# A change to a kernel

A Trainium2 kernel in raw Bass. Each change is traced through the code before it is run; then its result is given, and at the end why.

## The inputs

The reference program's inputs, by name, type and shape:

~~~text
L0_attn_x: float32 [1, 4096, 256]
L0_attn_W_in: float32 [4384, 256]
L0_attn_b_in: float32 [4384]
L0_attn_conv_w: float32 [2304, 4]
L0_attn_dt_bias: float32 [32]
L0_attn_A_log: float32 [32]
L0_attn_D: float32 [32]
L0_attn_norm_w: float32 [2048]
L0_attn_W_out: float32 [256, 2048]
L0_attn_b_out: float32 [256]
L0_ffn_w_gate: float32 [16, 256]
L0_ffn_w1_e: float32 [16, 128, 256]
L0_ffn_w3_e: float32 [16, 128, 256]
L0_ffn_w2_e: float32 [16, 256, 128]
L0_ffn_w1_s: float32 [256, 256]
L0_ffn_w3_s: float32 [256, 256]
L0_ffn_w2_s: float32 [256, 256]
L1_attn_Wq: float32 [256, 256]
L1_attn_gq: float32 [256]
L1_attn_bq: float32 [256]
L1_attn_Wk: float32 [256, 256]
L1_attn_gk: float32 [256]
L1_attn_bk: float32 [256]
L1_attn_Wv: float32 [256, 256]
L1_attn_gv: float32 [256]
L1_attn_bv: float32 [256]
L1_attn_Wp: float32 [256, 256]
L1_attn_bp: float32 [256]
L1_ffn_Wg: float32 [8, 256]
L1_ffn_W1: float32 [8, 512, 256]
L1_ffn_W2: float32 [8, 512, 256]
L1_ffn_W3: float32 [8, 256, 512]
~~~

## The kernel

This version passes the check below. Parts that the changes do not touch are left out, as marked.

~~~python
import numpy as np
import concourse.bass as bass
from concourse import mybir
from contextlib import ExitStack
F32 = mybir.dt.float32
I32 = mybir.dt.int32
ALU = mybir.AluOpType
ACT = mybir.ActivationFunctionType
AX = mybir.AxisListType
ds = bass.ds
P = 128
S, D = 4096, 256
T = S // P
KD = D // P
# ... lines 15 to 18 left out
H, HP, N = 32, 64, 128
INTER = H * HP
CH = INTER // P
CC = CH + 2
TAPS = 4
TB = 2
BLK = TB * P
NB = S // BLK
NQ = 4
HQ = H // NQ
CQ = CH // NQ
GW = HQ * HP
# ... lines 31 to 64 left out
def reached(eng, sem, step, ring=0, per=1):
# ... lines 66 to 74 left out
        self.eng, self.sem, self.count = eng, sem, 0
# ... lines 76 to 81 left out
def middle(ap, n):
    return ap.unsqueeze(1).to_broadcast([ap.shape[0], n, ap.shape[1]])
def tokens(dram, t, n=1):
    return dram.rearrange("(t p) d -> p t d", p=P)[:, ds(t, n), :]
# ... lines 86 to 106 left out
def constants(nc, top, sem):
    sb = lambda n, s, d=F32: top.enter_context(nc.sbuf_tensor(n, s, d))
    k = {
        "ident": sb("ident", [P, P]),
        "upto": sb("upto", [P, P]),
        "before": sb("before", [P, P]),
        "ones": sb("ones", [P, P]),
    }
    zeroed, built = sem("const_zeroed"), sem("const_built")
    with nc.Block() as block:
        @block.gpsimd
        def _(pool):
            nc.gpsimd.memset(k["ident"][:], 0.0).then_inc(zeroed, 1)
            nc.gpsimd.memset(k["upto"][:], 1.0).then_inc(zeroed, 1)
            nc.gpsimd.memset(k["before"][:], 1.0).then_inc(zeroed, 1)
            nc.gpsimd.memset(k["ones"][:], 1.0).then_inc(zeroed, 1)
            pool.wait_ge(zeroed, 4)
            for name, op, fill in (("ident", ALU.not_equal, 1.0), ("upto", ALU.is_ge, 0.0),
# ... lines 125 to 129 left out
def norm_phase(nc, sem, tag, k, xs, x_dram, xnT, rows, w_small, small, ns, loads, stats=None, blank=None):
# ... lines 131 to 133 left out
    with ctx:
        known = stats is not None
# ... lines 136 to 146 left out
        with nc.Block() as block:
            @block.sync
            def _(sp):
                if x_dram is not None:
# ... lines 151 to 154 left out
                def step(s):
                    g = s.back(1)
                    if g.inside(NG):
                        reached(sp, s_xn, g)
                        sp.dma_start(tokens(rows, g.n * BIG, BIG), xn[:, g.slot(4)]).then_inc(s_row[g.slot(4)], 16)
# ... lines 160 to 163 left out
            def _(dve):
                if not known:
                    for n in range(4):
                        dve.wait_ge(s_x[n], 16)
                        for i in range(n * T // 16, (n + 1) * T // 16):
                            for u in range(4):
                                one = lambda a: a[:, ds(i * 4 + u, 1), :].rearrange("p a s -> p (a s)")
# ... lines 171 to 183 left out
                def step(s):
                    if s.inside(NG):
                        reached(dve, s_t, s, 4)
                        landed(dve, s_row, s, 4)
                        for u in range(BIG):
                            t = s.n * BIG + u
                            one = lambda a: a[:, ds(t, 1)]
                            ins = nc.vector.tensor_scalar(xn[:, s.slot(4), u, :],
                                                          xs[:, ds(t, 1), :].rearrange("p a d -> p (a d)"),
# ... lines 193 to 195 left out
                    if q.inside(NG):
                        reached(dve, s_q, q)
                        nc.vector.tensor_copy(small[:, ds(q.n * BIG, BIG), :],
# ... lines 199 to 201 left out
            def _(act):
# ... lines 203 to 206 left out
                def step(s):
                    g = s.back(1)
                    if g.inside(NG):
                        reached(act, s_t, g)
                        for c in range(KD):
                            ins = nc.scalar.activation(xnT[:, c, ds(g.n * GT, GT)], t_ps[g.slot(2)][c][:], ACT.Copy)
                        ins.then_inc(s_tc, 1)
                    p = s.back(2)
                    if p.inside(NG):
                        reached(act, s_q, p, 2)
                        reached(act, s_p, p)
                        nc.scalar.activation(proj[:, p.slot(2), :], p_ps[:], ACT.Copy).then_inc(s_pc, 1)
                pipeline(NG, 3, step)
            @block.tensor
            def _(pe):
                def step(s):
                    if s.inside(NG):
                        reached(pe, s_tc, s, 2)
                        reached(pe, s_xn, s)
                        for u in range(BIG):
                            for c in range(KD):
                                ins = nc.tensor.transpose(t_ps[s.slot(2)][c][:, u * P:(u + 1) * P],
                                                          xn[:, s.slot(4), u, c * P:(c + 1) * P], k["ident"][:])
                        ins.then_inc(s_t, 1)
                    p = s.back(2)
                    if p.inside(NG):
                        reached(pe, s_pc, p, 1)
                        reached(pe, s_tc, p)
                        for c in range(KD):
                            ins = nc.tensor.matmul(p_ps[:], w_small[:, c, :], xnT[:, c, ds(p.n * GT, GT)],
# ... lines 237 to 239 left out
                    if q.inside(NG):
                        reached(pe, s_qc, q, 1)
                        reached(pe, s_pc, q)
                        for u in range(BIG):
                            ins = nc.tensor.transpose(q_ps[:, u * P:(u + 1) * P],
                                                      proj[:, q.slot(2), u * P:(u + 1) * P], k["ident"][:])
                        ins.then_inc(s_q, 1)
                pipeline(NG, 3, step)
def route_phase(nc, sem, tag, k, small, e_n, k_n, nt, groups, posi, pay, etab, table=None, extra=None, s_blank=None):
# ... lines 249 to 251 left out
    with ctx:
# ... lines 253 to 258 left out
        onesT = k["ones"][:, 0:T]
        first_row = SPARE if table is None else 0
# ... lines 261 to 269 left out
        if table is not None:
# ... lines 271 to 277 left out
        with nc.Block() as block:
            @block.scalar
            def _(act):
                if groups:
                    nc.scalar.activation(sc[:], small[:, :, 0:e_n], ACT.Sigmoid).then_inc(s_sc, 1)
                else:
                    nc.scalar.activation(sc[:], small[:, :, 0:e_n], ACT.Copy).then_inc(s_sc, 1)
# ... lines 285 to 289 left out
            def _(pe):
                pe.wait_ge(s_sel, 1)
                nc.tensor.matmul(within[:, 0:W], k["before"][:], sel[:].rearrange("p t e -> p (t e)"),
                                 start=True, stop=True)
                nc.tensor.matmul(totals[:, 0:W], k["ones"][:], sel[:].rearrange("p t e -> p (t e)"),
# ... lines 295 to 298 left out
            def _(pool):
# ... lines 300 to 304 left out
                if table is not None:
# ... lines 306 to 312 left out
            def _(sp):
                if table is not None:
# ... lines 315 to 321 left out
            def _(dve):
                link = Chain(dve, s_ch)
                v = nc.vector
                def ranks(dst, src, n, buf):
                    for e in range(n):
                        one = src[:, :, e:e + 1]
                        if e + 1 < n:
                            ins = v.tensor_tensor(buf[:, :, e + 1:, e], one.to_broadcast([P, T, n - 1 - e]), src[:, :, e + 1:], ALU.is_ge)
                        if e:
                            ins = v.tensor_tensor(buf[:, :, :e, e], one.to_broadcast([P, T, e]), src[:, :, :e], ALU.is_gt)
# ... lines 332 to 353 left out
                if extra:
                    extra["middle"](dve)
# ... lines 356 to 377 left out
                link(v.tensor_tensor_scan(endt[:], k["ones"][:, 0:e_n], ntf[:], 0.0, ALU.mult, ALU.add))
# ... lines 379 to 381 left out
                link(v.scalar_tensor_tensor(pos[:], middle(base[:], T), float(P), pos[:], ALU.mult, ALU.add))
# ... lines 383 to 389 left out
                if table is not None:
# ... lines 391 to 393 left out
                if table is not None:
# ... lines 395 to 398 left out
                link(v.tensor_tensor(ecmp[:], middle(endt[0:1, :], nt), bcast(jf[:], e_n), ALU.is_le))
# ... lines 400 to 408 left out
def decay_work(nc, ctx, sem, k, small, bias_dt, a_log, dt, tabs, acum_dram, eacum_dram, w_out, norm_col, s_weights, big):
# ... lines 410 to 418 left out
    s_u, s_e, s_ch, s_adt, s_sum, s_rows, s_rowc, s_k, s_exp, s_st, s_ch2, s_den, s_rec, s_rowe = (sem("dt_" + n) for n in (
        "u", "exp", "chain", "adt", "sums", "rows", "rows_kept", "diff", "exps", "stored", "tabs_chain", "denominator", "reciprocal", "rows_exped"))
# ... lines 421 to 424 left out
    def gpsimd(pool):
# ... lines 426 to 430 left out
        link(v.tensor_tensor(u[:], small[:, :, E0:SM0], middle(bias_dt[:, 0, :], T), ALU.add))
# ... lines 432 to 437 left out
    def middle_of_vector(dve):
# ... lines 439 to 451 left out
        link(v.scalar_tensor_tensor(u[:], dt[:], -1.0, middle(ea[:], T), ALU.mult, ALU.mult))
# ... lines 453 to 464 left out
    def scalar(act):
# ... lines 466 to 469 left out
        for g in range(T // BIG):
            act.wait_ge(s_rows, g + 1)
            nc.scalar.activation(rowsT[:, g, :], row_ps[g % 2][:, 0:P], ACT.Copy).then_inc(s_rowc, 1)
# ... lines 473 to 475 left out
        for c in range(CH):
            nc.scalar.activation(w_out[:, c, :], w_out[:, c, :], ACT.Copy, scale=norm_col[:, c:c + 1])
# ... lines 478 to 480 left out
    def tensor(pe):
        pe.wait_ge(s_adt, 1)
        flat = u[:].rearrange("p t h -> p (t h)")
        for n in range(2):
            nc.tensor.matmul(sum_ps[n][:], k["upto"][:], flat[:, n * cols:(n + 1) * cols], start=True, stop=True)
            ins = nc.tensor.matmul(tot_ps[n][:], k["ones"][:], flat[:, n * cols:(n + 1) * cols], start=True, stop=True)
        ins.then_inc(s_sum, 1)
        for g in range(T // BIG):
            if g >= 2:
                pe.wait_ge(s_rowc, g - 1)
            nc.tensor.matmul(row_ps[g % 2][:, 0:P], flat[:, g * P:(g + 1) * P], k["upto"][:],
# ... lines 492 to 509 left out
    return {"gpsimd": gpsimd, "middle": middle_of_vector, "vector": vector, "scalar": scalar, "tensor": tensor, "sync": sync}
class Events:
    def __init__(self, sem, per, base=0):
        self.sem, self.per, self.base = sem, per, base
    def wait(self, eng, i, n):
        value = i * self.per + n + self.base
        if value > 0:
            eng.wait_ge(self.sem, value)
DEPTH = 2
def slots(body):
    for n in range(NB * NQ + DEPTH):
        def at(lag):
            i, q = divmod(n - lag, NQ)
            return (i, q) if 0 <= i < NB else None
        body(at(0), at(1), at(2))
def ssd_phase(nc, sem, k, xpad, w_proj, w_out, bias, conv, d_col, dt, tabs, acum_dram, eacum_dram, ss, mo_dram,
              rows, posi, pay, by_slot):
    ctx = ExitStack()
    sb = lambda n, s, d=F32: ctx.enter_context(nc.sbuf_tensor("m_" + n, s, d))
    OLD = TAPS - 1
    PW = BLK + OLD
    with ctx:
        cv = sb("cv", [P, 6, BLK])
        hT = sb("hT", [P, CC, BLK])
        cT = sb("cT", [P, BLK])
        gT = sb("gT", [P, 2 * CQ, BLK])
        hdt = sb("hdt", [P, 2, TB, GW])
        btok = sb("btok", [P, TB, N])
        ta = sb("ta", [P, TB, H])
        tb = sb("tb", [P, TB, 2, H])
        gm = sb("gm", [P, TB, P])
# ... lines 541 to 545 left out
        sq = sb("sq", [P, 2, CQ, P])
        sqacc = sb("sqacc", [P, TB, CQ, P])
        sqf = sb("sqf", [P, TB, P])
        bsum, wsum = sb("bsum", [P, CC]), sb("wsum", [P, OLD, CC])
        early = sb("early", [P, OLD, CC])
        mo = sb("mo", [P, TB, D])
        xrow = sb("xrow", [P, TB, K0, RW])
        bank = lambda n: ctx.enter_context(nc.psum_tensor("m_" + n, [P, GT], F32))
        hp, gp, up, tr, out_ps = [bank("hp0"), bank("hp1")], bank("gp"), bank("up"), bank("tr"), bank("out")
        yt = [bank("yt0"), bank("yt1")]
        ev = lambda name, per, base=0: Events(sem("m_" + name), per, base)
        conv_of = lambda c: c + 2 if c < CH else c - CH
        chunk_of = lambda n: n - 2 if n >= 2 else CH + n
        hproj, heva, tapped = ev("h_projected", CC), ev("h_kept", CC), ev("tapped", CC * OLD)
        silued = ev("silued", CC // 2)
        gproj, gkept = ev("g_projected", CH), ev("g_kept", CH)
        turned, turn_kept = ev("turned", CC), ev("turn_kept", CC)
        ta_done, tb_done, c_copied = ev("sums_copied", 1), ev("decays_copied", 1), ev("c_copied", 1)
        exped, mixed, scaled = ev("exped", STEPS), ev("mixed", STEPS), ev("c_scaled", STEPS)
        off, upd, diag = ev("off_done", STEPS), ev("update_done", STEPS), ev("diag_done", STEPS)
        y3d, gated = ev("y3_done", STEPS), ev("gated", STEPS)
        grown, hddd, aged = ev("state_grown", STEPS), ev("hdd_done", STEPS), ev("state_aged", STEPS)
        squared, summed = ev("squared", STEPS), ev("squares_summed", STEPS - TB)
        outd, mok = ev("out_done", STEPS), ev("mo_kept", 1)
        ss_done, ss_kept, folded = ev("ss_done", 1), ev("ss_kept", 1), ev("squares_folded", 2 * TB)
        s_ar = [sem(f"m_rows_loaded{n}") for n in range(4)]
        s_er = [sem(f"m_decay_rows_loaded{n}") for n in range(TB)]
        s_mo = sem("m_mo_stored")
        s_scat = [sem.lasting(f"m_scattered{n}") for n in range(TB)]
        s_row = [sem(f"m_token_rows{n}") for n in range(TB)]
        s_bias, s_init, s_dve = (sem("m_" + n) for n in ("tap_bias", "init", "bias_chain"))
        rows_e = eacum_dram.rearrange("t h l -> t (h l)")
        def fresh(q):
            first = [0, 1] if q == 0 else []
            own = [conv_of(q * CQ + c) for c in range(CQ)]
            soon = first + own[:2]
            return soon + [None] * (4 - len(soon)), own[2:]
        with nc.Block() as block:
            @block.sync
            def _(sp):
                def token_rows(i, t):
                    if i:
                        sp.wait_ge(s_scat[t], i * (K0 * 16))
                    row = tokens(rows, i * TB + t)
                    sp.dma_start(xrow[:, t, :, 0:D], row.to_broadcast([P, K0, D])).then_inc(s_row[t], 16)
                    sp.dma_start(xrow[:, t, :, D:RW].bitcast(I32), pay[:, i * TB + t]).then_inc(s_row[t], 16)
                def body(w, u, v):
                    if not w:
                        return
                    i, q = w
                    if i == 0 and q == 0:
                        token_rows(0, 0)
                    if q == 1:
                        token_rows(i, 1)
                    if q == NQ - 1 and i + 1 < NB:
                        token_rows(i + 1, 0)
                    for t in range(TB):
                        s = q * TB + t
                        diag.wait(sp, i, s - 3)
                        src = acum_dram[ds(i * TB + t, 1), q].rearrange("a b h l -> (a b) (h l)")
                        sp.dma_start(ar[:, s % 4].rearrange("p h l -> p (h l)"),
                                     src.unsqueeze(1).to_broadcast([VB, VW, HQ * P])).then_inc(s_ar[s % 4], 16)
                    for t in range(TB):
                        s = q * TB + t
                        off.wait(sp, i, s - 1)
                        src = rows_e[ds(i * TB + t, 1), q * HQ * P:(q + 1) * HQ * P]
                        sp.dma_start(er[:, t].rearrange("p h l -> p (h l)"),
                                     src.rearrange("a n -> (a n)").partition_broadcast(P)).then_inc(s_er[t], 16)
                sp.sem_inc(s_mo, 16)
                slots(body)
                sp.wait_ge(s_mo, NB * 16 + 16)
            @block.gpsimd
            def _(pool):
# ... lines 619 to 621 left out
                def scale(i, q, t):
# ... lines 623 to 625 left out
                    g.tensor_tensor(er[:, t], er[:, t], middle(cT[:, t * P:(t + 1) * P], HQ), ALU.mult).then_inc(scaled.sem, 1)
                def weigh(i, q, t):
                    s = q * TB + t
                    turn_kept.wait(pool, i, 2 + (q + 1) * CQ)
                    tb_done.wait(pool, i, 1)
                    upd.wait(pool, i, s - 1)
                    g.tensor_tensor(hdd[:, s % 2].rearrange("p (h c) -> p h c", c=HP),
                                    hdt[:, q % 2, t].rearrange("p (h c) -> p h c", c=HP),
                                    bcast(tb[:, t, 0, q * HQ:(q + 1) * HQ], HP), ALU.mult).then_inc(hddd.sem, 1)
                def age(i, q, t):
# ... lines 636 to 638 left out
                    sv = state[:, q * GW:(q + 1) * GW].rearrange("p (h c) -> p h c", c=HP)
                    g.tensor_tensor(sv, sv, bcast(tb[:, t, 1, q * HQ:(q + 1) * HQ], HP), ALU.mult).then_inc(aged.sem, 1)
# ... lines 641 to 647 left out
                def fold_squares(i, t):
                    summed.wait(pool, i, STEPS - 2 * TB + t + 1)
                    half = sqacc[:, t, 0:CQ // 2]
                    g.tensor_tensor(half, half, sqacc[:, t, CQ // 2:CQ], ALU.add).then_inc(folded.sem, 1)
                    folded.wait(pool, i, 2 * t + 1)
                    ss_done.wait(pool, i, 0)
                    g.tensor_tensor(sqf[:, t], sqacc[:, t, 0], sqacc[:, t, 1], ALU.add).then_inc(folded.sem, 1)
# ... lines 655 to 681 left out
                for t in range(TB):
                    pool.wait_ge(s_scat[t], NB * K0 * 16)
            @block.scalar
            def _(act):
                a = nc.scalar.activation
                act.wait_ge(s_bias, 1)
                def first_tap(i, n):
                    c = chunk_of(n)
                    hproj.wait(act, i, n + 1)
                    silued.wait(act, i, n // 2 - 2)
                    a(cv[:, n % 6, :], hp[n % 2][:, OLD:PW], ACT.Identity, bias=bsum[:, c:c + 1],
                      scale=conv[:, c, OLD:TAPS]).then_inc(heva.sem, 1)
                def silu(i, q, pair):
                    n = pair * 2
                    tapped.wait(act, i, (n + 2) * OLD)
                    if pair:
                        y3d.wait(act, i, (q + 1) * TB - STEPS)
                    else:
                        turned.wait(act, i, 2 - CC)
                        c_copied.wait(act, i, 0)
                    a(hT[:, n:n + 2, :], cv[:, n % 6:n % 6 + 2, :], ACT.Silu).then_inc(silued.sem, 1)
                def gate(i, q, c):
                    gproj.wait(act, i, q * CQ + c + 1)
                    outd.wait(act, i, (q - 1) * TB)
                    squared.wait(act, i, (q - 1) * TB)
                    cc = q * CQ + c
                    a(gT[:, q % 2 * CQ + c, :], gp[:, 0:BLK], ACT.Silu, bias=bias[:, cc:cc + 1]).then_inc(gkept.sem, 1)
                def square(i, q, t):
                    s = q * TB + t
                    gated.wait(act, i, s + 1)
                    src = gT[:, q % 2 * CQ:(q % 2 + 1) * CQ, t * P:(t + 1) * P]
                    if q:
                        summed.wait(act, i, s - 3)
                        a(sq[:, s % 2], src, ACT.Square).then_inc(squared.sem, 1)
                    else:
                        folded.wait(act, i, 0)
                        a(sqacc[:, t], src, ACT.Square).then_inc(squared.sem, 1)
                def exps(i, q, t):
                    s = q * TB + t
                    act.wait_ge(s_ar[s % 4], (i * 2 + s // 4) * 16 + 16)
                    ta_done.wait(act, i, 1)
                    for h in range(HQ):
                        row = ar[:, s % 4, h, :]
                        ins = a(row, row, ACT.Exp, bias=ta[:, t, q * HQ + h:q * HQ + h + 1])
                    ins.then_inc(exped.sem, 1)
                def body(w, u, v):
                    soon, late = fresh(w[1]) if w else ([None] * 4, [])
                    if u:
# ... lines 730 to 732 left out
                    for c in range(CQ):
# ... lines 734 to 736 left out
                                silu(*u, u[1] * 2 + 2)
                        if soon[c] is not None:
                            first_tap(w[0], soon[c])
                        if c == 1 and v:
                            square(*v, 1)
                    for t in range(TB):
                        if w:
                            exps(*w, t)
                            first_tap(w[0], late[t])
                    if v and v[1] == NQ - 1:
                        i = v[0]
                        outd.wait(act, i, STEPS)
                        act.wait_ge(s_mo, i * 16 + 16)
                        a(mo[:].rearrange("p t d -> p (t d)"), out_ps[:], ACT.Copy).then_inc(mok.sem, 1)
                        mok.wait(act, i, 1)
                        act.dma_start(tokens(mo_dram, i * TB, TB), mo[:]).then_inc(s_mo, 16)
                    if u:
                        square(*u, 0)
                    if v and v[1] == NQ - 1:
                        i = v[0]
                        ss_done.wait(act, i, 1)
                        a(ss[:, ds(i * TB, TB)], tr[:, BLK:BLK + TB], ACT.Copy).then_inc(ss_kept.sem, 1)
                slots(body)
            @block.vector
            def _(dve):
                v_ = nc.vector
                link = Chain(dve, s_dve)
                b, w_ = bias[:, CH:CH + CC], lambda j: conv[:, :, j]
                link(v_.tensor_tensor(wsum[:, 0, :], w_(0), w_(1), ALU.add))
                link(v_.tensor_tensor(wsum[:, 1, :], wsum[:, 0, :], w_(2), ALU.add))
                link(v_.tensor_tensor(wsum[:, 2, :], wsum[:, 1, :], w_(3), ALU.add))
                link(v_.tensor_tensor(early[:, 0, :], b, wsum[:, 1, :], ALU.mult))
                link(v_.tensor_tensor(early[:, 1, :], b, wsum[:, 0, :], ALU.mult))
                link(v_.tensor_tensor(early[:, 2, :], b, w_(0), ALU.mult))
                link(v_.tensor_tensor(bsum[:], b, wsum[:, 2, :], ALU.mult))
                dve.sem_inc(s_bias, 1)
                def taps(i, n, between=None):
                    c = chunk_of(n)
                    heva.wait(dve, i, n + 1)
                    o = cv[:, n % 6, :]
                    if i == 0:
                        fix = v_.tensor_tensor(o[:, 0:OLD], o[:, 0:OLD], early[:, :, c], ALU.subtract)
                        link(fix)
                    for j in range(OLD):
                        if j:
                            tapped.wait(dve, i, n * OLD + j)
                        v_.scalar_tensor_tensor(o, hp[n % 2][:, j:j + BLK], conv[:, c, j:j + 1], o,
                                                ALU.mult, ALU.add).then_inc(tapped.sem, 1)
                        if j == 0 and between:
                            between()
                def mix(i, q, t):
                    s = q * TB + t
                    exped.wait(dve, i, s + 1)
                    turn_kept.wait(dve, i, 1)
                    v_.scalar_tensor_tensor(ar[:, s % 4], ar[:, s % 4], 3.0e38, middle(gm[:, t, :], HQ),
                                            ALU.min, ALU.mult).then_inc(mixed.sem, 1)
                def keep(i, q, c):
                    cc = q * CQ + c
                    turned.wait(dve, i, cc + 3)
                    diag.wait(dve, i, (q - 1) * TB)
                    hddd.wait(dve, i, (q - 1) * TB)
                    v_.tensor_tensor(hdt[:, q % 2, :, c * P:(c + 1) * P].rearrange("p t (h d) -> p t h d", d=HP),
                                     tr[:, 0:BLK].rearrange("p (t h d) -> p t h d", t=TB, d=HP),
                                     dt[:, ds(i * TB, TB), 2 * cc:2 * cc + 2].unsqueeze(3)
                                     .to_broadcast([P, TB, 2, HP]), ALU.mult).then_inc(turn_kept.sem, 1)
                def grow(i, q, t):
                    s = q * TB + t
                    upd.wait(dve, i, s + 1)
                    aged.wait(dve, i, s + 1)
                    cols = slice(q * GW, (q + 1) * GW)
                    v_.tensor_tensor(state[:, cols], state[:, cols], up[:], ALU.add).then_inc(grown.sem, 1)
                def finish(i, q, t):
                    s = q * TB + t
                    diag.wait(dve, i, s + 1)
                    gated.wait(dve, i, s)
                    for c in range(CQ):
                        cc, cols = q * CQ + c, slice(c * P, (c + 1) * P)
                        ins = v_.scalar_tensor_tensor(y1[:, cols], hT[:, conv_of(cc), t * P:(t + 1) * P],
                                                      d_col[:, cc:cc + 1], yt[s % 2][:, cols], ALU.mult, ALU.add)
                    ins.then_inc(y3d.sem, 1)
                    y3d.wait(dve, i, s + 1)
                    gkept.wait(dve, i, (q + 1) * CQ)
                    gg = gT[:, q % 2 * CQ:(q % 2 + 1) * CQ, t * P:(t + 1) * P]
                    v_.tensor_tensor(gg, gg, y1[:].rearrange("p (c l) -> p c l", l=P), ALU.mult).then_inc(gated.sem, 1)
                def body(w, u, v):
                    soon, late = fresh(w[1]) if w else ([None] * 4, [])
                    if w and w[1] == 0:
                        exped.wait(dve, w[0], 0)
                        v_.tensor_copy(ta[:], tabs[:, ds(w[0] * TB, TB), 0, :]).then_inc(ta_done.sem, 1)
                    if u and u[1] == 0:
                        i = u[0]
                        silued.wait(dve, i, 1)
                        scaled.wait(dve, i, 0)
                        v_.tensor_copy(cT[:], hT[:, 1, :]).then_inc(c_copied.sem, 1)
                        hddd.wait(dve, i, 0)
                        aged.wait(dve, i, 0)
                        v_.tensor_copy(tb[:], tabs[:, ds(i * TB, TB), 1:3, :]).then_inc(tb_done.sem, 1)
                        src = tr[:, 0:BLK].rearrange("p (t c) -> p t c", t=TB)
                        turned.wait(dve, i, 1)
                        v_.tensor_tensor(gm[:], src, middle(k["upto"][:], TB), ALU.mult).then_inc(turn_kept.sem, 1)
                        turned.wait(dve, i, 2)
                        upd.wait(dve, i, 0)
                        v_.tensor_copy(btok[:], src).then_inc(turn_kept.sem, 1)
                    if u:
                        mix(*u, 0)
                        mix(*u, 1)
                    for c in range(CQ):
                        if u:
                            keep(*u, c)
                        if soon[c] is not None:
                            taps(w[0], soon[c])
                    if w:
                        taps(w[0], late[0], (lambda: grow(*u, 0)) if u else None)
                    elif u:
                        grow(*u, 0)
                    if u:
                        finish(*u, 0)
                    if w:
                        taps(w[0], late[1])
                    if u:
                        grow(*u, 1)
                        finish(*u, 1)
                slots(body)
            @block.tensor
            def _(pe):
                mm = nc.tensor.matmul
                def project(i, n):
                    tapped.wait(pe, i, (n - 1) * OLD)
                    col = (CH + chunk_of(n)) * P
                    for kd in range(KD):
                        ins = mm(hp[n % 2][:, 0:PW], w_proj[:, kd, col:col + P], xpad[:, kd, ds(i * BLK, PW)],
                                 start=kd == 0, stop=kd == KD - 1)
                    ins.then_inc(hproj.sem, 1)
                def project_gate(i, q, c):
                    cc = q * CQ + c
                    gkept.wait(pe, i, cc)
                    for kd in range(KD):
                        ins = mm(gp[:, 0:BLK], w_proj[:, kd, cc * P:(cc + 1) * P], xpad[:, kd, ds(i * BLK + OLD, BLK)],
                                 start=kd == 0, stop=kd == KD - 1)
                    ins.then_inc(gproj.sem, 1)
                def turn(i, n):
                    turn_kept.wait(pe, i, n)
                    silued.wait(pe, i, n // 2 + 1 if n >= 2 else 1)
                    for t in range(TB):
                        rows = slice(t * P, (t + 1) * P)
                        if n == 0:
                            ins = mm(tr[:, rows], hT[:, 0, rows], hT[:, 1, rows], start=True, stop=True)
                        else:
                            ins = nc.tensor.transpose(tr[:, rows], hT[:, 0 if n == 1 else n, rows], k["ident"][:])
                    ins.then_inc(turned.sem, 1)
                def from_state(i, q, t):
                    s = q * TB + t
                    scaled.wait(pe, i, s + 1)
                    grown.wait(pe, i, s)
                    y3d.wait(pe, i, s - 1)
                    for h in range(HQ):
                        hc, c = (q * HQ + h) * HP, h // 2
                        half = slice(h % 2 * HP, (h % 2 + 1) * HP)
                        ins = mm(yt[s % 2][half, c * P:(c + 1) * P], state[:, hc:hc + HP], er[:, t, h, :],
                                 start=h < 2, stop=False, skip_group_check=True)
                    ins.then_inc(off.sem, 1)
                def update(i, q, t):
                    s = q * TB + t
                    hddd.wait(pe, i, s + 1)
                    grown.wait(pe, i, s)
                    mm(up[:], btok[:, t, :], hdd[:, s % 2], start=True, stop=True).then_inc(upd.sem, 1)
                def inside(i, q, t):
                    s = q * TB + t
                    mixed.wait(pe, i, s + 1)
                    for h in range(HQ):
                        c = h // 2
                        half = slice(h % 2 * HP, (h % 2 + 1) * HP)
                        ins = mm(yt[s % 2][half, c * P:(c + 1) * P], hdt[:, q % 2, t, h * HP:(h + 1) * HP], ar[:, s % 4, h, :],
                                 start=False, stop=True, skip_group_check=True)
                    ins.then_inc(diag.sem, 1)
                def project_out(i, q, t):
                    s = q * TB + t
                    gated.wait(pe, i, s + 1)
                    if s == 0:
                        mok.wait(pe, i, 0)
                    for c in range(CQ):
                        cc = q * CQ + c
                        ins = mm(out_ps[:, t * D:(t + 1) * D], gT[:, q % 2 * CQ + c, t * P:(t + 1) * P], w_out[:, cc, :],
                                 start=s == 0 and c == 0, stop=cc == CH - 1, skip_group_check=True)
                    ins.then_inc(outd.sem, 1)
                def add_up(i):
                    folded.wait(pe, i, 2 * TB)
                    turn_kept.wait(pe, i + 1 if i + 1 < NB else i, 2 + CQ if i + 1 < NB else CC)
                    ss_kept.wait(pe, i, 0)
                    for t in range(TB):
                        ins = mm(tr[:, BLK + t:BLK + t + 1], sqf[:, t, :], k["ones"][:, 0:1], start=True, stop=True)
                    ins.then_inc(ss_done.sem, 1)
                def body(w, u, v):
                    soon, late = fresh(w[1]) if w else ([None] * 4, [])
                    if u and u[1] == 0:
                        turn(u[0], 0)
                    for c in range(CQ):
                        if u:
                            project_gate(*u, c)
                            if u[1] == 0 and c == 0:
                                turn(u[0], 1)
                        if soon[c] is not None:
                            project(w[0], soon[c])
                        if u:
                            if u[1] == 1 and c == 0:
                                ss_kept.wait(pe, u[0], 0)
                            turn(u[0], 2 + u[1] * CQ + c)
                    if u:
                        from_state(*u, 0)
                    if w:
                        project(w[0], late[0])
                    if u:
                        update(*u, 0)
                        inside(*u, 0)
                    if w:
                        project(w[0], late[1])
                    if v:
                        project_out(*v, 1)
                    if u:
                        from_state(*u, 1)
                        update(*u, 1)
                        inside(*u, 1)
                    if v and v[1] == NQ - 1:
                        add_up(v[0])
                    if u:
                        project_out(*u, 0)
                slots(body)
# ... lines 964 to 968 left out
def expert_phase(nc, sem, tag, k, rows, table, by_slot, etab, wup, wdown, e_n, f, nt, y_dram, load):
# ... lines 970 to 974 left out
    with ctx:
        sorted_rows = by_slot is not None
# ... lines 977 to 1000 left out
        with nc.Block() as block:
# ... lines 1002 to 1030 left out
            def _(pool):
                def gather(n):
# ... lines 1033 to 1037 left out
                    pool.indirect_dma_start(xg[:, n % XR, :], None, rows,
# ... lines 1039 to 1062 left out
            def _(act):
                def step(s):
                    a = s.back(1)
                    if a.inside(nt):
                        reached(act, s_up, a)
                        reached(act, s_hid, a, 2)
                        nc.scalar.activation(sil[:, a.slot(2), :], u_ps[a.slot(2)][0][:, 0:f], ACT.Silu).then_inc(s_sil, 1)
                    b = s.back(2)
                    if b.inside(nt):
                        reached(act, s_ht, b)
                        reached(act, s_dn, b, 2)
                        nc.scalar.activation(hidT[:, b.slot(2), :], h_ps[:, 0:f], ACT.Copy).then_inc(s_hk, 1)
# ... lines 1075 to 1098 left out
            def _(pe):
                held = {}
                def expert(s):
                    if s.n not in held:
                        held[s.n] = pe.value_load(etab[0:1, ds(s.n, 1)], min_val=0, max_val=e_n - 1)
                    return held[s.n]
                def step(s):
                    if s.inside(nt):
                        reached(pe, s_xk, s, 1)
                        landed(pe, s_xg, s)
                        for c in range(KD):
                            ins = nc.tensor.transpose(x_ps[:, c * P:(c + 1) * P], xg[:, s.slot(XR), c * P:(c + 1) * P], k["ident"][:])
                        ins.then_inc(s_xt, 1)
                    a = s.back(1)
                    if a.inside(nt):
# ... lines 1114 to 1117 left out
                        for b in range(UB):
                            width = 2 * f // UB
                            for c in range(KD):
                                ins = nc.tensor.matmul(u_ps[a.slot(2)][b][:, 0:width], xgT[:, a.slot(2), c, :],
                                                       wup[:, c, ds(e * (2 * f) + b * width, width)],
# ... lines 1123 to 1125 left out
                    if b.inside(nt):
                        reached(pe, s_hk, b, 1)
                        reached(pe, s_hid, b)
                        for c in range(FC):
                            ins = nc.tensor.transpose(h_ps[:, c * P:(c + 1) * P], hid[:, b.slot(2), c * P:(c + 1) * P], k["ident"][:])
                        ins.then_inc(s_ht, 1)
                    d = s.back(3)
                    if d.inside(nt):
# ... lines 1134 to 1136 left out
                        for c in range(FC):
                            ins = nc.tensor.matmul(d_ps[d.slot(2)][:, 0:D], hidT[:, d.slot(2), c * P:(c + 1) * P],
                                                   wdown[:, ds(e * (FC * D) + c * D, D)], start=c == 0, stop=c == FC - 1)
                        ins.then_inc(s_dn, 1)
                pipeline(nt, 3, step)
def join_phase(nc, sem, xs, x_dram, mo_dram, ss, b_out, xnT, w13s, w2s, y_dram, stats):
# ... lines 1143 to 1147 left out
    with ctx:
# ... lines 1149 to 1159 left out
        with nc.Block() as block:
# ... lines 1161 to 1185 left out
            def _(act):
                act.wait_ge(s_v, 1)
                nc.scalar.activation(rs[:], ss[:], ACT.Sqrt).then_inc(s_std, 1)
                for g in range(0, NG):
                    for c in range(FSC):
                        act.wait_ge(s_up, g * FSC + c + 1)
                        act.wait_ge(s_hs, g * FSC + 1)
                        nc.scalar.activation(sil[:, c, :], h1[c][:], ACT.Silu).then_inc(s_sil, 1)
            @block.vector
            def _(dve):
# ... lines 1196 to 1198 left out
                v.tensor_scalar(ss[:], ss[:], 1.0 / INTER, SSD_EPS, ALU.mult, ALU.add).then_inc(s_v, 1)
                dve.wait_ge(s_std, 1)
                v.reciprocal(ss[:], rs[:]).then_inc(s_rs, 1)
                dve.wait_ge(s_rs, 1)
                for g2 in range(0, NG // 2):
                    for gg in range(2):
# ... lines 1205 to 1210 left out
                        for u in range(BIG):
# ... lines 1212 to 1216 left out
                            v.scalar_tensor_tensor(a, mr[:, u, :], ss[:, ds(t, 1)], xr[:, u, :],
# ... lines 1218 to 1225 left out
                            v.tensor_tensor(xs[:, ds(t, 1), :], acc[:, r:r + 1, :],
                                            d_ps[u][:, 0:D].unsqueeze(1), ALU.add).then_inc(s_dk, 1)
                            dve.wait_ge(s_dk, t + 1 + BIG)
                            v.bn_stats(stats[:, ds(t, 1), :].rearrange("p a s -> p (a s)"),
                                       xs[:, ds(t, 1), :].rearrange("p a d -> p (a d)"))
            @block.tensor
            def _(pe):
                pe.sem_inc(s_dn, 2 * BIG)
                def up(g):
                    for c in range(FSC):
                        pe.wait_ge(s_hs, g * FSC + 1)
                        for bank, off in ((h1[c], 0), (h3[c], FS)):
                            for kd in range(KD):
                                ins = nc.tensor.matmul(bank[:], w13s[:, kd, off + c * P:off + (c + 1) * P],
                                                       xnT[:, kd, ds(g * GT, GT)], start=kd == 0, stop=kd == KD - 1)
# ... lines 1241 to 1257 left out
def attn_phase(nc, sem, k, xs, xnT, w_qkv, w_p, bn_g, bn_b, bp, s_weights, n_weights, posi, pay, table):
# ... lines 1259 to 1262 left out
    with ctx:
# ... lines 1264 to 1271 left out
        bank = [ctx.enter_context(nc.psum_tensor(f"a_bank{n}", [P, GT], F32)) for n in range(8)]
# ... lines 1273 to 1278 left out
        with nc.Block() as block:
            @block.gpsimd
            def _(pool):
# ... lines 1282 to 1288 left out
                nc.gpsimd.tensor_tensor(xs[:], xs[:], middle(bp[:], T), ALU.add).then_inc(s_bp, 1)
# ... lines 1290 to 1292 left out
            def _(pe):
                pe.wait_ge(s_weights, 16 * n_weights)
                pe.sem_inc(s_pj, 1)
                for g in range(0, NG):
                    for r in range(R):
                        pe.wait_ge(s_kept, g * R + r + 1)
                        pe.wait_ge(s_st, g * R + r + 1)
                        for c in range(KD):
                            ins = nc.tensor.matmul(bank[r % 2][:], w_qkv[:, c, r * P:(r + 1) * P],
                                                   xnT[:, c, ds(g * GT, GT)], start=c == 0, stop=c == KD - 1)
# ... lines 1303 to 1305 left out
                def v_step(s):
                    if s.inside(NG):
                        reached(pe, s_v, s)
                        reached(pe, s_vk, s, 1)
                        for u in range(BIG):
                            for c in range(KD):
                                ins = nc.tensor.transpose(bank[u // 2][:, (u % 2) * D + c * P:(u % 2) * D + (c + 1) * P],
                                                          vs[:, s.slot(2), c, u * P:(u + 1) * P], k["ident"][:])
# ... lines 1314 to 1340 left out
            def _(act):
                act.sem_inc(s_kept, 2)
                for g in range(0, NG):
                    for r in range(R):
                        act.wait_ge(s_pj, g * R + r + 2)
                        act.wait_ge(s_st, g * R + r + 3)
                        nc.scalar.activation(raw[:, r, ds(g * GT, GT)], bank[r % 2][:], ACT.Copy).then_inc(s_kept, 1)
# ... lines 1348 to 1350 left out
                def v_step(s):
                    if s.inside(NG):
                        reached(act, s_vt, s, 2)
                        for c in range(KD):
                            r = 2 * KD + c
                            ins = nc.scalar.activation(vs[:, s.slot(2), c, :], raw[:, r, ds(s.n * GT, GT)], ACT.Sigmoid,
                                                       bias=a_b[:, r:r + 1], scale=a_s[:, r:r + 1])
# ... lines 1358 to 1361 left out
                def o_step(s):
                    if s.inside(NG):
                        reached(act, s_o, s, 2)
                        reached(act, s_qk, s, 2)
                        for c in range(KD):
                            for dst, r in ((qk, c), (kk, KD + c)):
                                ins = nc.scalar.activation(dst[:, s.slot(2), c, :], raw[:, r, ds(s.n * GT, GT)], ACT.Sigmoid,
                                                           bias=a_b[:, r:r + 1], scale=a_s[:, r:r + 1])
# ... lines 1370 to 1372 left out
            def _(dve):
                v = nc.vector
                dve.sem_inc(s_st, 2)
                for g in range(0, NG):
                    for r in range(R):
                        dve.wait_ge(s_pj, g * R + r + 2)
                        v.bn_stats(stats[:, r, ds(g, 1), :].rearrange("p a s -> p (a s)"), bank[r % 2][:]).then_inc(s_st, 1)
# ... lines 1380 to 1414 left out
                v.scalar_tensor_tensor(vv[:], vv[:], SCALE, middle(mask[:], KD), ALU.mult, ALU.mult).then_inc(s_vm, 1)
# ... lines 1416 to 1420 left out
                def o_step(s):
# ... lines 1422 to 1425 left out
                    if a.inside(NG):
                        reached(dve, s_o, a)
                        for u in range(BIG):
                            t = a.n * BIG + u
                            ins = v.tensor_tensor(xs[:, ds(t, 1), :], xs[:, ds(t, 1), :],
# ... lines 1431 to 1468 left out
def program(nc, x, w_proj, b_proj, b_dt, conv_w, dt_bias, a_log, d_col, norm_col, w_out, b_out,
            w_small0, w_dt, w13, w2, w13_s, w2_s, w_qkv, w_p, bn_g, bn_b, bp, w_gate1, w12, w3, out):
    dram = lambda n, s, d=F32: nc.dram_tensor(n, s, d, kind="Internal").ap()
    rows = dram("xn_rows", (S, D))
# ... lines 1473 to 1477 left out
    with ExitStack() as top:
        sem = lambda n: top.enter_context(nc.semaphore(n))
# ... lines 1480 to 1482 left out
        xpad = sb("xnT", [P, KD, TAPS - 1 + S])
        xnT = xpad[:, :, TAPS - 1:]
# ... lines 1485 to 1488 left out
        ss = sb("ss", [P, T])
        s_w0, s_w1, s_blank = sem("layer0_weights"), sem("layer1_weights"), sem("slots_blanked")
        with ExitStack() as ssd:
# ... lines 1492 to 1494 left out
            wpj, wo = sb("wpj", [P, KD, (CH + CC) * P]), sb("wo", [P, CH, D])
            bias, conv, dcol, ncol = sb("bias", [P, CH + CC]), sb("conv", [P, CC, TAPS]), sb("dcol", [P, CH]), sb("ncol", [P, CH])
            with ExitStack() as pre:
# ... lines 1498 to 1501 left out
                with ExitStack() as first:
# ... lines 1503 to 1511 left out
                    with nc.Block() as block:
                        @block.vector
                        def _(dve):
                            nc.vector.memset(wsm[:], 0.0).then_inc(s_z, 1)
                            nc.vector.memset(xpad[:, :, 0:TAPS - 1], 0.0)
# ... lines 1517 to 1525 left out
                    pairs = ((bias, b_proj), (conv, conv_w), (dcol, d_col), (ncol, norm_col),
# ... lines 1527 to 1529 left out
                    with Semaphores(nc, sem) as own:
                        norm_phase(nc, own, "n0_", k, xs, x, xnT, rows, wsm, small, SM0, loads, blank=blank)
                with ExitStack() as e, Semaphores(nc, sem) as own:
                    route_phase(nc, own, "r0_", k, small, E0, K0, NT0, True, posi0, pay0, etab0, None,
                                decay_work(nc, e, own, k, small, bias_dt, alog, dt, tabs, acum, eacum, wo, ncol, s_w0, ((wo, w_out), (wpj, w_proj))), s_blank)
            with Semaphores(nc, sem) as own:
                ssd_phase(nc, own, k, xpad, wpj, wo, bias, conv, dcol, dt, tabs, acum, eacum, ss, mo, rows, posi0, pay0, by_slot0)
# ... lines 1537 to 1547 left out
        with ExitStack() as e:
# ... lines 1549 to 1565 left out
            with Semaphores(nc, sem) as own:
                join_phase(nc, own, xs, x, mo, ss, b_out_sb, xnT, w13s, w2s, y0, stats1)
        with ExitStack() as e:
            small = sb0(e)("small1", [P, T, E1])
            with Semaphores(nc, sem) as own:
                norm_phase(nc, own, "n1_", k, xs, None, xnT, rows, wsm1, small, E1, [], stats1)
# ... lines 1572 to 1575 left out
        with ExitStack() as e:
# ... lines 1577 to 1579 left out
            with Semaphores(nc, sem) as own:
                expert_phase(nc, own, "e1_", k, rows, table1, None, etab1, wup, wdn, E1, F1, NT1, y1, load)
        with Semaphores(nc, sem) as own:
            last_phase(nc, own, xs, y1, out)
def layout(i):
# ... lines 1585 to 1587 left out
    big = (CH + CC) * P
# ... lines 1589 to 1593 left out
    return {
        "x": a["L0_attn_x"].reshape(S, D),
        "w_proj": kp(w_in[:big]), "b_proj": col(b_in[:big]), "b_dt": b_in[big:],
        "conv_w": np.ascontiguousarray(a["L0_attn_conv_w"].reshape(CC, P, TAPS).transpose(1, 0, 2)),
        "dt_bias": a["L0_attn_dt_bias"], "a_log": a["L0_attn_A_log"],
        "d_col": col(np.repeat(a["L0_attn_D"], HP)), "norm_col": col(a["L0_attn_norm_w"]),
# ... lines 1600 to 1620 left out
~~~

## The check

Each version is built for the chip and then run in the instruction-level simulator with its race detector on. The run must end, and the outputs must be finite and agree with the reference within bounds. A version can fail by a data race, a semaphore race, a deadlock, NaN or inf, wrong values, a read of memory that it has not written, or a refusal by the build. The simulator fills memory that was never written with NaN and refuses most reads of bytes that still belong to an earlier tile.

## Change 1, to the kernel above

~~~diff
--- before.py
+++ after.py
@@ -575,6 +575,8 @@
         s_row = [sem(f"m_token_rows{n}") for n in range(TB)]
         s_bias, s_init, s_dve = (sem("m_" + n) for n in ("tap_bias", "init", "bias_chain"))
         rows_e = eacum_dram.rearrange("t h l -> t (h l)")
+        side = lambda n: slice(n % 2 * BLK, n % 2 * BLK + BLK)
+        ss_ps = hp[1][:, 2 * BLK - TB:2 * BLK]
         def fresh(q):
             first = [0, 1] if q == 0 else []
             own = [conv_of(q * CQ + c) for c in range(CQ)]
@@ -705,7 +707,7 @@
                     outd.wait(act, i, (q - 1) * TB)
                     squared.wait(act, i, (q - 1) * TB)
                     cc = q * CQ + c
-                    a(gT[:, q % 2 * CQ + c, :], gp[:, 0:BLK], ACT.Silu, bias=bias[:, cc:cc + 1]).then_inc(gkept.sem, 1)
+                    a(gT[:, q % 2 * CQ + c, :], gp[:, side(c)], ACT.Silu, bias=bias[:, cc:cc + 1]).then_inc(gkept.sem, 1)
                 def square(i, q, t):
                     s = q * TB + t
                     gated.wait(act, i, s + 1)
@@ -755,7 +757,7 @@
                     if v and v[1] == NQ - 1:
                         i = v[0]
                         ss_done.wait(act, i, 1)
-                        a(ss[:, ds(i * TB, TB)], tr[:, BLK:BLK + TB], ACT.Copy).then_inc(ss_kept.sem, 1)
+                        a(ss[:, ds(i * TB, TB)], ss_ps, ACT.Copy).then_inc(ss_kept.sem, 1)
                 slots(body)
             @block.vector
             def _(dve):
@@ -796,7 +798,7 @@
                     diag.wait(dve, i, (q - 1) * TB)
                     hddd.wait(dve, i, (q - 1) * TB)
                     v_.tensor_tensor(hdt[:, q % 2, :, c * P:(c + 1) * P].rearrange("p t (h d) -> p t h d", d=HP),
-                                     tr[:, 0:BLK].rearrange("p (t h d) -> p t h d", t=TB, d=HP),
+                                     tr[:, side(c)].rearrange("p (t h d) -> p t h d", t=TB, d=HP),
                                      dt[:, ds(i * TB, TB), 2 * cc:2 * cc + 2].unsqueeze(3)
                                      .to_broadcast([P, TB, 2, HP]), ALU.mult).then_inc(turn_kept.sem, 1)
                 def grow(i, q, t):
@@ -831,12 +833,12 @@
                         hddd.wait(dve, i, 0)
                         aged.wait(dve, i, 0)
                         v_.tensor_copy(tb[:], tabs[:, ds(i * TB, TB), 1:3, :]).then_inc(tb_done.sem, 1)
-                        src = tr[:, 0:BLK].rearrange("p (t c) -> p t c", t=TB)
+                        src = [tr[:, side(n)].rearrange("p (t c) -> p t c", t=TB) for n in range(2)]
                         turned.wait(dve, i, 1)
-                        v_.tensor_tensor(gm[:], src, middle(k["upto"][:], TB), ALU.mult).then_inc(turn_kept.sem, 1)
+                        v_.tensor_tensor(gm[:], src[0], middle(k["upto"][:], TB), ALU.mult).then_inc(turn_kept.sem, 1)
                         turned.wait(dve, i, 2)
                         upd.wait(dve, i, 0)
-                        v_.tensor_copy(btok[:], src).then_inc(turn_kept.sem, 1)
+                        v_.tensor_copy(btok[:], src[1]).then_inc(turn_kept.sem, 1)
                     if u:
                         mix(*u, 0)
                         mix(*u, 1)
@@ -869,20 +871,21 @@
                     ins.then_inc(hproj.sem, 1)
                 def project_gate(i, q, c):
                     cc = q * CQ + c
-                    gkept.wait(pe, i, cc)
+                    gkept.wait(pe, i, cc - 1)
                     for kd in range(KD):
-                        ins = mm(gp[:, 0:BLK], w_proj[:, kd, cc * P:(cc + 1) * P], xpad[:, kd, ds(i * BLK + OLD, BLK)],
+                        ins = mm(gp[:, side(c)], w_proj[:, kd, cc * P:(cc + 1) * P], xpad[:, kd, ds(i * BLK + OLD, BLK)],
                                  start=kd == 0, stop=kd == KD - 1)
                     ins.then_inc(gproj.sem, 1)
                 def turn(i, n):
-                    turn_kept.wait(pe, i, n)
+                    turn_kept.wait(pe, i, n - 1)
                     silued.wait(pe, i, n // 2 + 1 if n >= 2 else 1)
                     for t in range(TB):
                         rows = slice(t * P, (t + 1) * P)
+                        into = tr[:, side(n)][:, rows]
                         if n == 0:
-                            ins = mm(tr[:, rows], hT[:, 0, rows], hT[:, 1, rows], start=True, stop=True)
+                            ins = mm(into, hT[:, 0, rows], hT[:, 1, rows], start=True, stop=True)
                         else:
-                            ins = nc.tensor.transpose(tr[:, rows], hT[:, 0 if n == 1 else n, rows], k["ident"][:])
+                            ins = nc.tensor.transpose(into, hT[:, 0 if n == 1 else n, rows], k["ident"][:])
                     ins.then_inc(turned.sem, 1)
                 def from_state(i, q, t):
                     s = q * TB + t
@@ -921,10 +924,9 @@
                     ins.then_inc(outd.sem, 1)
                 def add_up(i):
                     folded.wait(pe, i, 2 * TB)
-                    turn_kept.wait(pe, i + 1 if i + 1 < NB else i, 2 + CQ if i + 1 < NB else CC)
                     ss_kept.wait(pe, i, 0)
                     for t in range(TB):
-                        ins = mm(tr[:, BLK + t:BLK + t + 1], sqf[:, t, :], k["ones"][:, 0:1], start=True, stop=True)
+                        ins = mm(ss_ps[:, t:t + 1], sqf[:, t, :], k["ones"][:, 0:1], start=True, stop=True)
                     ins.then_inc(ss_done.sem, 1)
                 def body(w, u, v):
                     soon, late = fresh(w[1]) if w else ([None] * 4, [])
@@ -938,8 +940,6 @@
                         if soon[c] is not None:
                             project(w[0], soon[c])
                         if u:
-                            if u[1] == 1 and c == 0:
-                                ss_kept.wait(pe, u[0], 0)
                             turn(u[0], 2 + u[1] * CQ + c)
                     if u:
                         from_state(*u, 0)
~~~

### Trace

1. The diff, hunk by hunk.
 - New names: `side(n)` gives columns 0..255 for even n and 256..511 for odd n (BLK = 256). `ss_ps` is `hp[1][:, 510:512]`.
 - `gate` (ScalarE) reads `gp[:, side(c)]` instead of `gp[:, 0:BLK]`.
 - The `ss` copy (ScalarE) reads `ss_ps` instead of `tr[:, 256:258]`.
 - `keep` (VectorE) reads `tr[:, side(c)]`.
 - `gm` reads side 0 of `tr`, `btok` side 1.
 - `project_gate` writes `gp[:, side(c)]`; its wait falls from `cc` to `cc - 1`.
 - `turn` writes `tr[:, side(n)]`; its wait falls from `n` to `n - 1`.
 - `add_up` loses its `turn_kept` wait and writes `ss_ps`.
 - The tensor body loses `ss_kept.wait(pe, u[0], 0)` before the first `turn` of q = 1.

2. Sizes and legality. Each `bank(...)` is `[P, GT]` F32. The column 510..511 of `ss_ps` and the 256..511 of `side(1)` need GT = 512, one 2 KiB bank. GT's line is left out, but the old `tr[:, BLK:BLK + TB]` already went past 256, and the names list eight tensors (`hp0 hp1 gp up tr out yt0 yt1`) for the eight banks. The operands are fp32 in PSUM, written by TensorE and read by ScalarE or VectorE, which is allowed. In `hp[1]`, `project` writes columns 0..258 (PW = 259), so 510..511 overlap none of its bytes.

3. Do writer and reader choose the same side? `turn(i, 2 + q*4 + c)` uses n with the parity of c, and `keep(i, q, c)` uses `side(c)` after `turned.wait(dve, i, cc + 3)`, i.e. n + 1 turns. For c = 0, q = 0: n = 2, side 0 both times. For cc = 15: n = 17, side 1. `gm` takes n = 0 on side 0 and `btok` n = 1 on side 1. The block edge also agrees: CC = 18 is even, so n = 17 leaves side 1 in use and the next n = 0 takes side 0. Data goes to the right consumer.

4. Are bytes overwritten too early? `turn(i, n)` waits for i*18 + n - 1 keeps, so turn n - 2, the last user of the same side, has been read. `project_gate(cc)` with `gkept` at cc - 1 has gate cc - 2 done. At n = 0, i = 0 the value is -1 and `Events.wait` skips it, which is correct as nothing was written before. By bytes the two-sided scheme holds.

5. Does it hold by bank? Both sides of `tr` are one PSUM bank, all four quadrants. The Trainium skill's PSUM page says that a TensorE write and a VectorE or ScalarE access to the same bank and quadrant at once raises `PSUM_COLLISION`, at disjoint columns too, and that the guard must be by bank and quadrant rather than by address. So the question becomes what orders turn n against the read of turn n - 1.

6. First trip, i = 0, u = (0, 0). TensorE's order is `turn(0, 0)`, `project_gate(0, 0, 0)`, `turn(0, 1)`.
 - `turn(0, 0)` writes `tr` columns 0..255 and increments `turned` to 1.
 - `project_gate(0, 0, 0)` waits `gkept` at -1, which is skipped.
 - `turn(0, 1)` waits `turn_kept` at 0, skipped, and `silued` at 1, already met by turn 0. It then writes `tr` columns 256..511.
 - VectorE waits `turned.wait(dve, i, 1)` and then reads `src[0]`, columns 0..255, into `gm`, incrementing `turn_kept` only afterwards.
 The `gm` read needs only `turned` = 1, and turn 1's write needs nothing from VectorE later than `turned` = 1. No wait lies between them in either direction. Before the change, `turn_kept.wait(pe, 0, 1)` held turn 1 until the `gm` read was over. The pair is now unordered on one bank.

7. A middle trip, q = 0: turn n = 3 waits `turn_kept` at 2, which is the `gm` and `btok` reads. `keep(0, 0, 0)` reads turn 2 on side 0 once `turned` reaches 3 and raises `turn_kept` to 3. Turn 3 writes side 1 of the same bank without needing that 3. Nothing else on TensorE in between waits for this keep: `project_gate(0, 0, 1)` looks at `gkept`, `project` at `tapped`, and the latter concerns taps issued after an earlier keep at most. For c = 1, `project(w, soon[1])` with n = 7 needs `tapped` at 18, chunk 5's taps from the previous slot, so it does not order this pair. The same fault repeats each turn.

8. `gp`: `project_gate(0, 0, 1)` writes columns 256..511 with `gkept` wanted at 0, skipped, while `gate(0, 0, 0)` reads columns 0..255 after `gproj` = 1. Its only direct guard, `gkept` at 1, is gone. An order through `silued` may arise from where the silu calls sit in ScalarE's loop; lines 730 to 736 are left out, so this pair is not needed for the verdict.

9. `add_up` into `hp[1]`. At v = (0, 3), u = (1, 0), w = (1, 1): `late` is [8, 9], and n = 9 uses `hp[1]`. TensorE issues `project(1, 9)`, then `project_out`, `from_state`, `update`, `inside`, then `add_up(0)`, which waits `folded` at 4 and `ss_kept` at 0. The waits between ask for `grown` (1, 1), raised inside chunk 8's taps, `scaled`, `hddd`, `mixed`, and `y3d` and `gated` of v. None asks for `heva` or `tapped` of chunk 9. So `add_up`'s write to columns 510..511 can meet `first_tap` or `taps` on columns 0..258 of that bank. The `ss` copy on ScalarE can likewise meet VectorE's taps of chunk 9.

10. Can the loosened waits deadlock? Every changed wait asks for a smaller value or is gone; the increments stay. No new cycle is formed. Each semaphore of the changed waits keeps one incrementing engine here, so no mixed increments appear on them. Values would be right if no accesses met: `start=True` in one side clears only bits, and each group is finished on TensorE, in order, before the next starts, so no partial sum is lost.

11. Weighing. The removed waits were those that kept two engines out of one bank: `turn_kept` at n, `gkept` at cc, and the two around `ss`. What replaces them guards bytes only. The first unordered pair met is turn 1's TensorE write to `tr` against VectorE's `gm` read of `tr`, in block 0; the same kind of pair follows in `tr` and `hp[1]`. No earlier fault of build, deadlock or value was found. The forecast is a data race, in the form of a PSUM bank conflict.

Verdict before the run: it fails with a data race (chance of passing: 6 in 100).

### Result

The version failed with a data race.

~~~text
PsumBankConflict: PSUM bank conflict (core 0): DVE READ(m_tr) and the earlier PE WRITE(m_tr) both use PSUM bank 4, partitions 0-31, and nothing orders them: the earlier instruction is PE instruction #144 and engine DVE is only synchronized with PE instructions through #140.
Prior Instruction I-12702 :  PE Matmult out=[dt.float32@m_tr_set+384:[[512, 128], [1, 128]]] in=[dt.float32@ident_set:[[128, 128], [1, 128]], dt.float32@m_hT_set+128:[[4608, 128], [1, 128]]] start_tensor_calc=True stop_tensor_calc=True is_transpose=True tile_size=(128, 128) tile_position=(0, 0)  update:S[m_turned]++1
Current Instruction I-7836 : DVE TensorTensor wait:S[m_turned]>=1 out=[dt.float32@m_gm_set:[[256, 128], [1, 256]]] in=[dt.float32@m_tr_set:[[512, 128], [1, 256]], dt.float32@upto_set:[[128, 128], [0, 2], [1, 128]]] op=AluOpType.mult  update:S[m_turn_kept]++1
~~~

## Why change 1 failed

Another version passed the same check. Against the failing version (the hunks that bear on the fault; one other is left out):

~~~diff
--- before.py
+++ after.py
@@ -575,8 +575,6 @@
         s_row = [sem(f"m_token_rows{n}") for n in range(TB)]
         s_bias, s_init, s_dve = (sem("m_" + n) for n in ("tap_bias", "init", "bias_chain"))
         rows_e = eacum_dram.rearrange("t h l -> t (h l)")
-        side = lambda n: slice(n % 2 * BLK, n % 2 * BLK + BLK)
-        ss_ps = hp[1][:, 2 * BLK - TB:2 * BLK]
         def fresh(q):
             first = [0, 1] if q == 0 else []
             own = [conv_of(q * CQ + c) for c in range(CQ)]
@@ -757,7 +755,7 @@
                     if v and v[1] == NQ - 1:
                         i = v[0]
                         ss_done.wait(act, i, 1)
-                        a(ss[:, ds(i * TB, TB)], ss_ps, ACT.Copy).then_inc(ss_kept.sem, 1)
+                        a(ss[:, ds(i * TB, TB)], tr[:, BLK:BLK + TB], ACT.Copy).then_inc(ss_kept.sem, 1)
                 slots(body)
             @block.vector
             def _(dve):
@@ -798,7 +796,7 @@
                     diag.wait(dve, i, (q - 1) * TB)
                     hddd.wait(dve, i, (q - 1) * TB)
                     v_.tensor_tensor(hdt[:, q % 2, :, c * P:(c + 1) * P].rearrange("p t (h d) -> p t h d", d=HP),
-                                     tr[:, side(c)].rearrange("p (t h d) -> p t h d", t=TB, d=HP),
+                                     tr[:, 0:BLK].rearrange("p (t h d) -> p t h d", t=TB, d=HP),
                                      dt[:, ds(i * TB, TB), 2 * cc:2 * cc + 2].unsqueeze(3)
                                      .to_broadcast([P, TB, 2, HP]), ALU.mult).then_inc(turn_kept.sem, 1)
                 def grow(i, q, t):
@@ -833,20 +831,22 @@
                         hddd.wait(dve, i, 0)
                         aged.wait(dve, i, 0)
                         v_.tensor_copy(tb[:], tabs[:, ds(i * TB, TB), 1:3, :]).then_inc(tb_done.sem, 1)
-                        src = [tr[:, side(n)].rearrange("p (t c) -> p t c", t=TB) for n in range(2)]
+                        src = tr[:, 0:BLK].rearrange("p (t c) -> p t c", t=TB)
                         turned.wait(dve, i, 1)
-                        v_.tensor_tensor(gm[:], src[0], middle(k["upto"][:], TB), ALU.mult).then_inc(turn_kept.sem, 1)
+                        v_.tensor_tensor(gm[:], src, middle(k["upto"][:], TB), ALU.mult).then_inc(turn_kept.sem, 1)
                         turned.wait(dve, i, 2)
                         upd.wait(dve, i, 0)
-                        v_.tensor_copy(btok[:], src[1]).then_inc(turn_kept.sem, 1)
+                        v_.tensor_copy(btok[:], src).then_inc(turn_kept.sem, 1)
                     if u:
                         mix(*u, 0)
                         mix(*u, 1)
                     for c in range(CQ):
                         if u:
                             keep(*u, c)
-                        if soon[c] is not None:
-                            taps(w[0], soon[c])
+                        if c and soon[c - 1] is not None:
+                            taps(w[0], soon[c - 1])
+                    if soon[-1] is not None:
+                        taps(w[0], soon[-1])
                     if w:
                         taps(w[0], late[0], (lambda: grow(*u, 0)) if u else None)
                     elif u:
@@ -871,21 +871,20 @@
                     ins.then_inc(hproj.sem, 1)
                 def project_gate(i, q, c):
                     cc = q * CQ + c
-                    gkept.wait(pe, i, cc - 1)
+                    gkept.wait(pe, i, cc)
                     for kd in range(KD):
-                        ins = mm(gp[:, side(c)], w_proj[:, kd, cc * P:(cc + 1) * P], xpad[:, kd, ds(i * BLK + OLD, BLK)],
+                        ins = mm(gp[:, 0:BLK], w_proj[:, kd, cc * P:(cc + 1) * P], xpad[:, kd, ds(i * BLK + OLD, BLK)],
                                  start=kd == 0, stop=kd == KD - 1)
                     ins.then_inc(gproj.sem, 1)
                 def turn(i, n):
-                    turn_kept.wait(pe, i, n - 1)
+                    turn_kept.wait(pe, i, n)
                     silued.wait(pe, i, n // 2 + 1 if n >= 2 else 1)
                     for t in range(TB):
                         rows = slice(t * P, (t + 1) * P)
-                        into = tr[:, side(n)][:, rows]
                         if n == 0:
-                            ins = mm(into, hT[:, 0, rows], hT[:, 1, rows], start=True, stop=True)
+                            ins = mm(tr[:, rows], hT[:, 0, rows], hT[:, 1, rows], start=True, stop=True)
                         else:
-                            ins = nc.tensor.transpose(into, hT[:, 0 if n == 1 else n, rows], k["ident"][:])
+                            ins = nc.tensor.transpose(tr[:, rows], hT[:, 0 if n == 1 else n, rows], k["ident"][:])
                     ins.then_inc(turned.sem, 1)
                 def from_state(i, q, t):
                     s = q * TB + t
@@ -924,9 +923,10 @@
                     ins.then_inc(outd.sem, 1)
                 def add_up(i):
                     folded.wait(pe, i, 2 * TB)
+                    turn_kept.wait(pe, i + 1 if i + 1 < NB else i, 2 + CQ if i + 1 < NB else CC)
                     ss_kept.wait(pe, i, 0)
                     for t in range(TB):
-                        ins = mm(ss_ps[:, t:t + 1], sqf[:, t, :], k["ones"][:, 0:1], start=True, stop=True)
+                        ins = mm(tr[:, BLK + t:BLK + t + 1], sqf[:, t, :], k["ones"][:, 0:1], start=True, stop=True)
                     ins.then_inc(ss_done.sem, 1)
                 def body(w, u, v):
                     soon, late = fresh(w[1]) if w else ([None] * 4, [])
@@ -940,6 +940,8 @@
                         if soon[c] is not None:
                             project(w[0], soon[c])
                         if u:
+                            if u[1] == 1 and c == 0:
+                                ss_kept.wait(pe, u[0], 0)
                             turn(u[0], 2 + u[1] * CQ + c)
                     if u:
                         from_state(*u, 0)
~~~

The message names the pair. The write is a transpose with output at `m_tr_set+384`, taken from `m_hT_set+128`: the second transpose of `turn(0, 1)`, t = 1 on side 1. The read is the `gm` tensor_tensor over 256 columns of `m_tr_set`, waiting only for `m_turned` >= 1, which `turn(0, 0)` provides. `turn_kept.wait(pe, i, n - 1)` asks for 0 at n = 1, and `Events.wait` skips 0. The intervening `project_gate(0, 0, 0)` asks `gkept` for -1, also skipped. So TensorE may write columns 256..511 while VectorE reads 0..255.

The columns differ but the bank does not: `tr` is the fifth bank tensor, and the message says bank 4. The rule is from the PSUM page: guard by bank × quadrant, not by address. The halves protect bytes only.

The repair's `turn_kept.wait(pe, i, n)`, with the turns and their VectorE reads back on `tr[:, 0:BLK]`, makes turn 1 wait until the `gm` read is counted. That wait, which also stood in the first passing kernel, orders the pair, so this is a cure.

A chip would be harmed whenever the two overlap: the PSUM page measured `PSUM_COLLISION`, status 1004 and mostly wrong read data for colliding engines, disjoint columns included (not run on a chip here).

The trace in hindsight. The forecast was right. Step 6 decided it and names the reported pair; step 5 supplies the bank rule. The message's 512-element `m_tr` row settles step 2's doubt about GT.

One claim is false. Step 7: "The same fault repeats each turn." `turn(0, 6)` is ordered after `keep(0, 0, 3)`: `update(0, 0, 0)` waits for `hddd` 1, and `weigh` waits for `turn_kept` at 2 + 4 = 6, which is that keep.

Step 8 rests on left-out ScalarE lines; the result does not settle it. Step 9's `hp[1]` fault (not run) is likely real. The passing version lacks it: `add_up` writes `tr` after `turn_kept` at 2 + CQ of the next block, and `ss_kept` guards the q = 1 turn.

To carry over. When a PSUM buffer is split into halves of one bank and a wait is loosened by one, check each TensorE write against the other engine's read of the other half. Disjoint columns do not keep two engines apart in a bank × quadrant.
